# A change to a kernel

A Trainium2 kernel in raw Bass. Each change is traced through the code before it is run; then its result is given, and at the end why.

## The inputs

From the reference program:

~~~python
kernel_name = 'mk_vit_tower_cls_d4_tok_img256_r4_79922d'
~~~

The reference program's inputs, by name, type and shape:

~~~text
x: float32 [64, 128, 64, 3]
cls_tok: float32 [1, 1, 64]
L0_tok_ln0_g: float32 [192]
L0_tok_ln0_b: float32 [192]
L0_tok_ln1_g: float32 [128]
L0_tok_ln1_b: float32 [128]
L0_tok_conv1_w: float32 [128, 128, 5, 3]
L0_tok_conv1_b: float32 [128]
L0_tok_conv2_w: float32 [128, 128, 5, 2]
L0_tok_conv2_b: float32 [128]
L0_tok_conv3_w: float32 [256, 128, 5, 2]
L0_tok_conv3_b: float32 [256]
L0_tok_out_w: float32 [128, 64]
L0_tok_out_b: float32 [64]
L0_attn_W_embed: float32 [3, 192, 64]
L0_attn_b_embed: float32 [3, 192]
L0_attn_W_out: float32 [64, 192]
L0_attn_b_out: float32 [64]
L0_ffn_Wg: float32 [64, 8]
L0_ffn_bg: float32 [8]
L0_ffn_W1: float32 [8, 64, 128]
L0_ffn_b1: float32 [8, 128]
L0_ffn_W2: float32 [8, 128, 64]
L0_ffn_b2: float32 [8, 64]
L1_attn_Wq: float32 [4, 64, 64]
L1_attn_Wk: float32 [4, 64, 64]
L1_attn_Wv: float32 [4, 64, 64]
L1_attn_Wo: float32 [4, 64, 64]
L1_attn_bo: float32 [4, 64]
L1_attn_g1: float32 [4, 64]
L1_attn_b1: float32 [4, 64]
L1_attn_W1: float32 [4, 64, 256]
L1_attn_bf1: float32 [4, 256]
L1_attn_W2: float32 [4, 256, 64]
L1_attn_bf2: float32 [4, 64]
L1_attn_g2: float32 [4, 64]
L1_attn_b2: float32 [4, 64]
L1_ffn_attention_mask: float32 [8, 1, 1, 1024]
L1_ffn_wr: float32 [64, 1]
L1_ffn_br: float32 [1]
L1_ffn_w1: float32 [64, 256]
L1_ffn_b1: float32 [256]
L1_ffn_w2: float32 [256, 64]
L1_ffn_b2: float32 [64]
L2_attn_Wq: float32 [64, 64]
L2_attn_bq: float32 [64]
L2_attn_Wk: float32 [64, 64]
L2_attn_bk: float32 [64]
L2_attn_Wv: float32 [64, 64]
L2_attn_bv: float32 [64]
L2_attn_Wo: float32 [64, 64]
L2_attn_bo: float32 [64]
L2_ffn_ln1_w: float32 [64]
L2_ffn_ln2_w: float32 [64]
L2_ffn_wq: float32 [64, 64]
L2_ffn_wk: float32 [32, 64]
L2_ffn_wv: float32 [32, 64]
L2_ffn_wo: float32 [64, 64]
L2_ffn_router_w: float32 [8, 64]
L2_ffn_w1: float32 [8, 170, 64]
L2_ffn_w2: float32 [8, 64, 170]
L2_ffn_w3: float32 [8, 170, 64]
L3_attn_wq: float32 [1024, 64]
L3_attn_wkv: float32 [128, 64]
L3_attn_wo: float32 [64, 1024]
L3_attn_q_norm_w: float32 [64]
L3_attn_k_norm_w: float32 [64]
L3_ffn_gate_w: float32 [64, 8]
L3_ffn_gate_b: float32 [8]
L3_ffn_w1: float32 [8, 64, 256]
L3_ffn_b1: float32 [8, 256]
L3_ffn_w2: float32 [8, 256, 64]
L3_ffn_b2: float32 [8, 64]
~~~

## The kernel

This version passes the check below. Parts that the changes do not touch are left out, as marked.

~~~python
from contextlib import ExitStack, contextmanager
import numpy as np
import concourse.bass as bass
from concourse import mybir
F32 = mybir.dt.float32
BF16 = mybir.dt.bfloat16
ALU = mybir.AluOpType
ACT = mybir.ActivationFunctionType
AX = mybir.AxisListType.X
P = 128
D = 64
HALVES = 2
# ... lines 13 to 20 left out
BANK = 512
# ... lines 22 to 25 left out
        self.sem, self.base, self.total = handle, CREDIT, 0
# ... lines 27 to 33 left out
class Phase:
    def __init__(self, tower, stack):
        self.tower, self.nc, self.stack = tower, tower.nc, stack
# ... lines 37 to 41 left out
    def ps(self, name, shape=(P, BANK), dtype=F32):
# ... lines 43 to 66 left out
def network(stack, tower, name, extra=None):
# ... lines 68 to 73 left out
def norm_phase(tower, src, dst, eps, center=True, gamma=None, beta=None, clip=None, residual=False, pos=None, loads=(), then=None):
# ... lines 75 to 185 left out
def gated_norm_phase(tower, src, dst, eps, gate, rows_t, top, weighted=False, copy16=None, offset=-1.0, counting=None, center=True,
# ... lines 187 to 195 left out
    with phase(tower) as ph:
        gw, gb = gate["w"], gate["b"]
        spread_ps = [ph.ps(f"spread{r}") for r in range(spread_ring)]
        var_ps, logit_ps, spare_ps = ph.ps("var", (P, 2 * BANK)), ph.ps("logit", (P, 2 * BANK)), ph.ps("spare")
# ... lines 200 to 225 left out
        def variances(t):
            at = BANK * (t % var_ring)
# ... lines 228 to 248 left out
        def by_chunk(ps, k):
            a, b = parts[k]
            return ps[:, BANK * k:BANK * k + slots * (b - a)].rearrange("p (c e) -> p c e", e=slots)
# ... lines 252 to 254 left out
        with nc.Block() as block:
# ... lines 256 to 265 left out
            def _(pe):
# ... lines 267 to 277 left out
                def judge(c):
# ... lines 279 to 282 left out
                    at = BANK * k + slots * (c - early * k)
# ... lines 284 to 303 left out
                def count(k):
# ... lines 305 to 308 left out
                    for x, to in enumerate((var_ps, logit_ps)):
                        mm = pe.matmul(to[:, BANK * k:BANK * k + wide_k], counting[:, x, :],
# ... lines 311 to 517 left out
def mlp_phase(tower, net, func, x, finish, load, experts=None, sum_into=None, store=None):
    nc, ring, span = tower.nc, 4, 2
    hidden_ring, row_ring = 8, 6
    with phase(tower) as ph:
# ... lines 522 to 549 left out
        def half(g):
            return slice(D * g, D * g + D)
        with nc.Block() as block:
# ... lines 553 to 648 left out
            def _(dve):
                def mask(s):
                    x = s // experts.parts
                    for g in range(HALVES):
                        k = HALVES * s + g
                        dve.wait_ge(act_done.sem, act_done.at(k + 1))
                        if g == 0:
                            dve.wait_ge(landed[x % row_ring].sem, landed[x % row_ring].at(32 * (x // row_ring + 1)))
                        dve.tensor_tensor(hid[k % hidden_ring][:], hid[k % hidden_ring][:], row[x % row_ring][:, g, :],
                                          ALU.mult).then_inc(masked.sem, 1)
# ... lines 659 to 674 left out
                for t in range(TILES):
                    for n in range(blocks if by_rows else 0):
                        mask(blocks * t + n)
# ... lines 678 to 722 left out
def small_attention_phase(tower, src, acc, w, causal, out_bias=None):
# ... lines 724 to 728 left out
    with phase(tower) as ph:
# ... lines 730 to 750 left out
        prob_t = [[ph.sb(f"prob_t{r}{g}", [P, BANK]) for g in two] for r in two]
# ... lines 752 to 759 left out
        wide = [ph.ps(f"wide{r}", (P, 2 * BANK)) for r in two]
        t_ps = [ph.ps(f"t{g}") for g in two]
        x_ps, o_ps = ph.ps("x"), ph.ps("o")
        score_ps = [[wide[r][:, BANK * g:BANK * g + BANK] for g in two] for r in two] if causal else [wide]
# ... lines 764 to 776 left out
        scored, peaked, lowered = [ph.counts(HALVES * PAIRS) for _ in range(3)]
# ... lines 778 to 784 left out
        def half(g):
            return slice(D * g, D * g + D)
# ... lines 787 to 810 left out
        ends = o_ps[:, BANK - 2 * P:BANK].rearrange("p (j g h) -> p j g h", g=HALVES, h=HEADS)
        with nc.Block() as block:
# ... lines 813 to 820 left out
            def _(pe):
                def project(t):
                    if causal:
# ... lines 824 to 826 left out
                        pe.matmul(wide[0][:, BANK:BANK + FRONT], wq_turned[:], src[:, front(t)],
# ... lines 828 to 831 left out
                        pe.matmul(wide[1][:, BANK:BANK + FRONT], wk_turned[:], src[:, front(t)],
                                  start=True, stop=True).then_inc(k_made.sem, 1)
                        return
                    at = (t % 2) * BANK
# ... lines 836 to 867 left out
                def score(j):
# ... lines 869 to 872 left out
                    if causal:
# ... lines 874 to 876 left out
                        for g in two:
                            pe.matmul(score_ps[r][g], q[half(g), first(j)],
                                      k_wide[j % RING3][half(g), :, :], start=False, stop=True).then_inc(scored.sem, 1)
                        return
                    for c in two:
                        for g in two:
                            mm = pe.matmul(score_ps[r][g][:, BANK * c:BANK * c + 2 * SEQ], q[half(g), first(j)],
                                           k_wide[j % RING3][half(g), 2 * c:2 * c + 2, :], start=True, stop=True)
                            if c:
                                mm.then_inc(scored.sem, 1)
# ... lines 887 to 962 left out
            def _(pool):
# ... lines 964 to 974 left out
                def widen_keys(j):
                    if j >= RING3:
                        pool.wait_ge(scored.sem, scored.at(HALVES * (j - RING3 + 1)))
# ... lines 978 to 1008 left out
            def _(act):
# ... lines 1010 to 1013 left out
                for t in range(FRONTS):
                    if not causal:
                        act.wait_ge(q_made.sem, q_made.at(t + 1))
                        at = (t % 2) * BANK
# ... lines 1018 to 1061 left out
            def _(dve):
# ... lines 1063 to 1073 left out
                for t in range(FRONTS):
# ... lines 1075 to 1083 left out
                    else:
                        dve.wait_ge(k_made.sem, k_made.at(t + 1))
                        at = (t % 2) * BANK
# ... lines 1087 to 1094 left out
                def lower(j):
                    r = j % depth
                    for g in two:
                        dve.wait_ge(scored.sem, scored.at(HALVES * j + g + 1))
# ... lines 1099 to 1176 left out
HALF_SEQ = P // 2
EARLY, LATE = 0, 1
def shared_front_phase(tower, src, w, keys_t, val, val_pair, end_t, end_row, last_val_t):
# ... lines 1180 to 1182 left out
    with phase(tower) as ph:
# ... lines 1184 to 1199 left out
        kv_ps = [ph.ps(f"kv{r}", (P, 2 * BANK)) for r in two]
# ... lines 1201 to 1214 left out
        def half(g):
            return slice(D * g, D * g + D)
# ... lines 1217 to 1226 left out
        with nc.Block() as block:
            @block.tensor
            def _(pe):
                def keys_values(n):
# ... lines 1231 to 1234 left out
                    for i in range(per):
                        at = (n * per + i) * SEQ
                        for g in two:
                            mm = pe.matmul(kv_ps[n % 2][:, BANK * g + P * i:BANK * g + P * i + P],
# ... lines 1239 to 1244 left out
                for c in two:
                    for g in two:
                        mm = pe.matmul(t_ps[c][32 * g:32 * g + 32, :], lasts(src)[half(g), :],
                                       wq[half(g), BANK * c:BANK * c + BANK], start=True, stop=True)
# ... lines 1249 to 1283 left out
                for t in range(4):
                    for slot in range(4):
                        for r in range(4):
                            for p in two:
                                b = 16 * t + 4 * r + slot
                                at = BANK * (t // 2) + SEQ * (t % 2)
# ... lines 1290 to 1345 left out
            def _(act):
# ... lines 1347 to 1352 left out
                for c in two:
                    ins = act.activation(last_square[:, BANK * c:BANK * c + BANK], t_ps[c][0:BATCHES, :], ACT.Square)
# ... lines 1355 to 1397 left out
            def _(dve):
# ... lines 1399 to 1413 left out
                for c in two:
                    for s, dst in enumerate((last, last_cross)):
                        dve.tensor_tensor(
                            dst[:, BANK * c:BANK * c + BANK].rearrange("p (h d) -> p h d", d=D),
# ... lines 1418 to 1458 left out
def shared_main_phase(tower, src, acc, w, keys_t, val, val_pair, end_t, end_row, last_val_t):
# ... lines 1460 to 1462 left out
    with phase(tower) as ph:
# ... lines 1464 to 1469 left out
        q_t = [ph.sb(f"q_t{r}", [P, 2, MS, HALF_SEQ]) for r in two]
        prob = [[ph.sb(f"prob{r}{ty}", [P, MS, HALF_SEQ * (1 + ty)]) for ty in two] for r in range(ring_p)]
        stat = [ph.sb(f"stat{r}", [P, 2, MS]) for r in two]
        total = [ph.sb(f"total{r}", [P, 2, MS]) for r in two]
        prob_t = [[ph.sb(f"prob_t{r}{ty}", [P, MS * (1 + ty) // 2, P]) for ty in two] for r in two]
        out = [ph.sb(f"out{r}", [P, MS, P]) for r in range(ring_o)]
        end_o = ph.sb("end_o", [P, BATCHES, MS])
        end_x = cross[0][:, 0:BANK].rearrange("p (b m) -> p b m", m=MS)
        y_sb = ph.sb("y_sb", [P, P])
        q_ps = ph.ps("q", (P, 2 * BANK))
        late_ps, early_ps = ph.ps("late", (P, 2 * BANK)), ph.ps("early")
# ... lines 1481 to 1486 left out
        scored, half_scored = ph.counts(2 * BATCHES), ph.counts(BATCHES)
# ... lines 1488 to 1491 left out
        end_spread, end_scaled, end_ready = [ph.counts(1) for _ in range(3)]
        def half(g):
            return slice(D * g, D * g + D)
        def where(n):
            return n // 2, n % 2, PAIRS * (n % 2) + n // 2
        def split(ap):
            return ap.rearrange("p (h s e) -> p h s e", s=2, e=32)
        def heads(ap):
            return ap.rearrange("p (h d) -> p h d", d=D)
        def late(ap):
            return ap.rearrange("p (c k) -> p c k", k=P)
        def early(ap):
            return ap.rearrange("p (c k) -> p c k", k=HALF_SEQ)
        scores = [early(early_ps[:]), late(late_ps[:])]
        def rounds_of(n):
            names = []
            if n + 1 < BATCHES:
                names += [("q0", n + 1), ("q1", n + 1)]
            if n >= 4 and n % 2 == 0:
                names.append(("y", (n - 4) // 2))
            if n >= 1:
                names += [(k, n - 1) for k in ("late0", "late1", "early")]
                if (n - 1) % 8 == 7:
                    names.append(("end", (n - 1) // 8))
            return names
        sequence = [name for n in range(-1, BATCHES + 1) for name in rounds_of(n)]
        sequence.append(("y", PAIRS - 1))
        place_of = {name: (k % 2, k // 2) for k, name in enumerate(sequence)}
        t_made, t_read = [[ph.counts(len(sequence[r::2])) for r in two] for _ in two]
        with nc.Block() as block:
            @block.sync
            def _(sp):
                def pair_values(part):
                    for g in two:
                        for r in two:
                            b = slice(PAIRS * g + 8 * part, PAIRS * g + 8 * part + 8)
                            sp.dma_start(val_pair[half(r), b, half(r)], val[half(0), b, :]).then_inc(
                                paired[part].sem, 16)
                pair_values(0)
                for j in range(PAIRS):
                    if j in (3, 6, 9):
                        pair_values(j // 3)
                    if j >= 3:
                        sp.wait_ge(projected.sem, projected.at(2 * (j - 2)))
                    for g in two:
                        sp.dma_start(swapped[j % 3][half(g), :], src[half(1 - g), j * SEQ:j * SEQ + P]).then_inc(
                            landed[j % 3].sem, 16)
            @block.tensor
            def _(pe):
                def start_round(name):
                    r, k = place_of[name]
                    if k:
                        pe.wait_ge(t_read[r].sem, t_read[r].at(k))
                    return t_ps[r], t_made[r].sem
                def round_copied(name):
                    r, k = place_of[name]
                    pe.wait_ge(t_read[r].sem, t_read[r].at(k + 1))
                def project(n):
                    j, g, _ = where(n)
                    if g == 0:
                        pe.wait_ge(landed[j % 3].sem, landed[j % 3].at(32 * (j // 3 + 1)))
                    if n:
                        pe.wait_ge(squared.sem, squared.at(n))
                        pe.wait_ge(turned.sem, turned.at(2 * n))
                    for c in two:
                        x = src[half(c), j * SEQ:j * SEQ + P] if c == g else swapped[j % 3][half(c), :]
                        mm = pe.matmul(q_ps[:, BANK * c:BANK * c + BANK], x, wq[half(c), BANK * c:BANK * c + BANK],
                                       start=True, stop=True)
                    mm.then_inc(projected.sem, 1)
                def turn_queries(n, c):
                    to, made = start_round((f"q{c}", n))
                    pe.wait_ge(normed.sem, normed.at(n + 1))
                    for i in range(4):
                        m = 4 * c + i
                        mm = pe.transpose(to[:, i * P:(i + 1) * P], rot[n % ring_q][:, m * P:(m + 1) * P],
                                          tower.ident[:])
                    mm.then_inc(made, 1)
                def score(n):
                    _, _, b = where(n)
                    round_copied(("q0", n))
                    round_copied(("q1", n))
                    if n:
# ... lines 1574 to 1581 stand in the diff
                                      start=True, stop=False)
                    def block_of(p, ty, i):
                        q = q_t[n % 2][half(p), ty, 2 * i:2 * i + 2, :].rearrange("p m t -> p (m t)")
                        c, wide = 4 * p + i, HALF_SEQ * (1 + ty)
                        ps = late_ps if ty == LATE else early_ps
                        return pe.matmul(ps[:, c * wide:(c + 1) * wide], q, keys_t[half(p), b, 0:wide],
                                         start=False, stop=i == 3)
                    mask(0, EARLY)
                    mask(1, LATE)
                    for i in range(4):
                        mm = block_of(0, EARLY, i)
                        if i == 3:
                            mm.then_inc(half_scored.sem, 1)
                        block_of(1, LATE, i)
                    mask(0, LATE)
                    block_of(0, LATE, 0)
                    pe.wait_ge(half_scored.sem, half_scored.at(n + 1))
                    mask(1, EARLY)
                    for i in range(4):
                        if i:
                            late_block = block_of(0, LATE, i)
                        early_block = block_of(1, EARLY, i)
                    late_block.then_inc(scored.sem, 1)
                    early_block.then_inc(scored.sem, 1)
                def turn_late(n, c):
                    to, made = start_round((f"late{c}", n))
                    pe.wait_ge(scaled.sem, scaled.at(2 * n + 1))
                    for i in range(4):
                        mm = pe.transpose(to[:, i * P:(i + 1) * P], prob[n % ring_p][LATE][:, 4 * c + i, :],
                                          tower.ident[:])
                    mm.then_inc(made, 1)
                def turn_early(n):
                    to, made = start_round(("early", n))
                    pe.wait_ge(scaled.sem, scaled.at(2 * n + 2))
                    for i in range(4):
                        mm = pe.transpose(to[:, i * P:(i + 1) * P], prob[n % ring_p][EARLY][:, 2 * i:2 * i + 2, :],
                                          tower.ident[:])
                    mm.then_inc(made, 1)
                def mix_late(n):
                    _, _, b = where(n)
                    for c in two:
                        round_copied((f"late{c}", n))
                    if n:
                        pe.wait_ge(o_read.sem, o_read.at(2 * n))
                    by_row = prob_t[n % 2][LATE][:].rearrange("p (i r) t -> p i r t", r=2)
                    for r in two:
                        mm = pe.matmul(o_ps[half(r), :], val[:, b, :], by_row[:, :, r, :], start=True, stop=True)
                    mm.then_inc(o_made.sem, 1)
                def mix_early(n):
                    j, _, b = where(n)
                    round_copied(("early", n))
                    pe.wait_ge(o_read.sem, o_read.at(2 * n + 1))
                    if n % 16 == 0:
                        pe.wait_ge(paired[j // 8].sem, paired[j // 8].at(64))
                    pe.matmul(o_ps[:], val_pair[:, b, :], prob_t[n % 2][EARLY][:], start=True, stop=True).then_inc(
                        o_made.sem, 1)
                def output(j):
                    to, made = start_round(("y", j))
                    pe.wait_ge(o_read.sem, o_read.at(4 * j + 4))
                    for c in range(MS):
                        for g in two:
                            mm = pe.matmul(to[half(g), 0:P], wo[:, c, :], out[(2 * j + g) % ring_o][:, c, :],
                                           start=c == 0, stop=c == MS - 1)
                    mm.then_inc(made, 1)
                def end_round(x):
                    to, made = start_round(("end", x))
                    for i in range(8):
                        n = 8 * x + i
                        _, _, b = where(n)
                        for p in two:
                            mm = pe.matmul(to[half(p), MS * i:MS * i + MS], val[:, b, :],
                                           end_t[:, p, MS * b:MS * b + MS], start=True, stop=True)
                    mm.then_inc(made, 1)
                for n in range(2):
                    project(n)
                turn_queries(0, 0)
                turn_queries(0, 1)
                project(2)
                for n in range(BATCHES + 1):
                    if n < BATCHES:
                        score(n)
                    if n + 1 < BATCHES:
                        turn_queries(n + 1, 0)
                    if n >= 2:
                        mix_early(n - 2)
                    if n + 3 < BATCHES:
                        project(n + 3)
                    if n + 1 < BATCHES:
                        turn_queries(n + 1, 1)
                    if n >= 4 and n % 2 == 0:
                        output((n - 4) // 2)
                    if n >= 1:
                        turn_late(n - 1, 0)
                        turn_late(n - 1, 1)
                        turn_early(n - 1)
                        mix_late(n - 1)
                        if (n - 1) % 8 == 7:
                            end_round((n - 1) // 8)
                mix_early(BATCHES - 1)
                output(PAIRS - 1)
                for r in two:
                    pe.wait_ge(t_read[r].sem, t_read[r].at(len(sequence[r::2])))
                pe.matmul(t_ps[0][:, :], to_half[:], end_row[:], start=True, stop=True).then_inc(end_spread.sem, 1)
                pe.wait_ge(end_ready.sem, end_ready.at(1))
                for m in range(MS):
                    for g in two:
                        mm = pe.matmul(t_ps[1][half(g), 0:PAIRS], wo_end[:, m, :],
# ... lines 1689 to 1691 left out
            def _(pool):
# ... lines 1693 to 1704 left out
                def scale(n, ty):
                    p, wide = prob[n % ring_p][ty], HALF_SEQ * (1 + ty)
                    pool.wait_ge(inverted.sem, inverted.at(n + 1))
                    pool.tensor_tensor(p[:], p[:], total[n % 2][:, ty, :, None].to_broadcast([P, MS, wide]),
# ... lines 1709 to 1718 left out
                for n in range(BATCHES + 1):
                    if n >= 1:
                        for ty in (LATE, EARLY):
                            scale(n - 1, ty)
# ... lines 1723 to 1730 left out
            def _(act):
# ... lines 1732 to 1747 left out
                def copy_queries(n, c):
                    turned_in, read = round_made((f"q{c}", n))
                    if n >= 2:
                        act.wait_ge(scored.sem, scored.at(2 * (n - 1)))
                    act.activation(q_t[n % 2][:, :, 4 * c:4 * c + 4, :],
                                   turned_in[:].rearrange("p (m y t) -> p y m t", y=2, t=HALF_SEQ),
                                   ACT.Copy).then_inc(read, 1)
                def exponentials(n, ty):
                    act.wait_ge(lowered.sem, lowered.at(2 * n + 2 - ty))
                    p = prob[n % ring_p][ty]
                    act.activation(p[:], p[:], ACT.Exp, scale=D ** -0.5).then_inc(exped.sem, 1)
                def copy_late(n, c):
                    turned_in, read = round_made((f"late{c}", n))
                    if n >= 2:
                        act.wait_ge(o_made.sem, o_made.at(2 * (n - 2) + 1))
                    act.activation(prob_t[n % 2][LATE][:, 4 * c:4 * c + 4, :],
                                   turned_in[:].rearrange("p (c t) -> p c t", t=P), ACT.Copy).then_inc(read, 1)
                def copy_early(n):
# ... lines 1766 to 1768 left out
                    act.activation(prob_t[n % 2][EARLY][:], turned_in[:].rearrange("p (c t) -> p c t", t=P),
                                   ACT.Copy).then_inc(read, 1)
                def copy_out(n, ty):
                    act.wait_ge(o_made.sem, o_made.at(2 * n + 2 - ty))
# ... lines 1773 to 1775 left out
                    act.activation(out[n % ring_o][:, :, HALF_SEQ * ty:HALF_SEQ * ty + HALF_SEQ], early(o_ps[:]),
# ... lines 1777 to 1794 left out
                for n in range(BATCHES + 1):
# ... lines 1796 to 1801 left out
                    if n >= 2:
                        copy_out(n - 2, EARLY)
# ... lines 1804 to 1808 left out
                    if n < BATCHES:
                        exponentials(n, LATE)
                    if n >= 1:
                        copy_early(n - 1)
                    if n < BATCHES:
                        exponentials(n, EARLY)
                    if n >= 1:
                        copy_out(n - 1, LATE)
# ... lines 1817 to 1820 left out
                copy_out(BATCHES - 1, EARLY)
                copy_output(PAIRS - 1)
            @block.vector
            def _(dve):
# ... lines 1825 to 1839 left out
                def lower(n, ty):
                    k = 2 * n + 2 - ty
                    if ty == LATE:
                        dve.wait_ge(scored.sem, scored.at(2 * n + 2))
                    dve.tensor_reduce(stat[n % 2][:, ty, :], scores[ty], AX, ALU.max).then_inc(topped.sem, 1)
                    dve.wait_ge(topped.sem, topped.at(k))
                    if n >= ring_p:
                        wait_made(("late1" if ty == LATE else "early", n - ring_p))
                    wide = HALF_SEQ * (1 + ty)
                    dve.tensor_tensor(prob[n % ring_p][ty][:], scores[ty], stat[n % 2][:, ty, :, None].to_broadcast(
                        [P, MS, wide]), ALU.subtract).then_inc(lowered.sem, 1)
                def sums(n):
                    if n >= 2:
                        dve.wait_ge(scaled.sem, scaled.at(2 * (n - 1)))
                    for ty in (LATE, EARLY):
                        dve.wait_ge(exped.sem, exped.at(2 * n + 2 - ty))
                        dve.tensor_reduce(total[n % 2][:, ty, :], prob[n % ring_p][ty][:], AX, ALU.add).then_inc(
# ... lines 1857 to 1861 left out
                for n in range(BATCHES + 1):
                    if n >= 1:
                        sums(n - 1)
                    if n < BATCHES:
                        for ty in (LATE, EARLY):
                            lower(n, ty)
# ... lines 1868 to 1883 left out
def shared_attention(tower, nc, src, acc, w):
    with ExitStack() as stack:
# ... lines 1886 to 1889 left out
        end_t, end_row = keep("shared_end", [P, 2, BANK]), keep("shared_end_row", [D, BANK])
# ... lines 1891 to 1896 left out
def linear_attention_phase(tower, hn, acc, maps, out_bias, v_ends, fresh):
# ... lines 1898 to 1902 left out
    with phase(tower) as ph:
# ... lines 1904 to 1942 left out
        def half(g):
            return slice(D * g, D * g + D)
# ... lines 1945 to 1952 left out
        with nc.Block() as block:
            @block.tensor
            def _(pe):
# ... lines 1956 to 1976 left out
                def turn_keys(t):
# ... lines 1978 to 1980 left out
                    else:
                        pe.transpose(ek_ps[:, TRIO * P:BANK], tower.ident[:], tower.ident[:])
                    for j in range(pairs[t]):
                        pe.transpose(ek_ps[:, j * P:(j + 1) * P], ek[t % 2][:, j, 0:P], tower.ident[:])
                    pe.transpose(ek_ps[0:pairs[t], TRIO * P:BANK], ek[t % 2][:, 0:pairs[t], P],
# ... lines 1986 to 2202 left out
    def __init__(self, tower, acc, bias, spread, weight_rows, finite=False):
        self.acc, self.bias, self.spread, self.weights = acc, bias, spread, weight_rows
        self.tower, self.finite = tower, finite
# ... lines 2206 to 2339 left out
        def half(g):
            return slice(D * g, D * g + D)
# ... lines 2342 to 2462 left out
        mlp_phase(tower, net, ACT.Relu, x, finish, finish.load, Experts(rows_t, 2, marks16=marks16), store=out)
# ... lines 2464 to 2478 left out
def tokenizer_phase(tower, h, column, front, constants):
# ... lines 2480 to 2482 left out
    block_of = half_rows + 2
    with phase(tower) as ph:
# ... lines 2485 to 2494 left out
        conv_in = [[ph.sb(f"in{k}{r}", [P, 2, 8 * n, block_of]) for r in two] for k, n in enumerate(planes_in)]
# ... lines 2496 to 2506 left out
        turned_s = [ph.sb(f"turned{r}", [P, BANK]) for r in two]
        held = ph.sb("held", [P, 1])
        c1_ps, c2_ps = ph.ps("c1", (P, 3 * BANK)), ph.ps("c2", (P, 3 * BANK))
# ... lines 2510 to 2529 left out
        with nc.Block() as block:
# ... lines 2531 to 2630 left out
            def _(pool):
                def clear_edges(k, r):
                    x = conv_in[k][r]
                    for edge in (0, block_of - 1):
                        ins = pool.memset(x[:, :, :, edge:edge + 1], 0.0)
                    ins.then_inc(cleared.sem, 1)
                def differ(k, t):
                    x = rows_of(conv_in[k][t % 2][:])
                    even, odd = x[:, 0, :, 0], x[:, 0, :, 1]
                    pool.tensor_tensor(x[:, 1, :, 0, :, 1:block_of], odd[:, :, :, 0:block_of - 1],
                                       even[:, :, :, 1:block_of], ALU.subtract)
                    pool.tensor_tensor(x[:, 1, :, 1, :, 1:block_of - 1], even[:, :, :, 1:block_of - 1],
                                       odd[:, :, :, 1:block_of - 1], ALU.subtract).then_inc(diffed[k].sem, 1)
                def first_in(t):
                    x = conv_in[0][t % 2]
                    inner = slice(1, block_of - 1)
# ... lines 2647 to 2651 left out
                def second_in(t):
                    x = conv_in[1][t % 2]
                    inner = slice(1, block_of - 1)
# ... lines 2655 to 2958 left out
        def half(g):
            return slice(D * g, D * g + D)
# ... lines 2961 to 3248 left out
def tower_program(nc, dram, out, stages):
    with ExitStack() as stack:
        handles = [nc.alloc_semaphore(name=f"signal{n}") for n in range(SEMAPHORES)]
        tower = Tower(nc, dram, handles)
# ... lines 3253 to 3256 left out
        tower.ident, tower.center, tower.average = [keep(n, [P, P]) for n in ("ident", "center", "average")]
        tower.rank8 = keep("rank8", [P, EXPERTS])
        tower.head_blocks = keep("head_blocks", [P, D])
        tower.spread2 = keep("spread2", [HALVES, P])
        tower.later = keep("later", [P, SEQ], BF16)
        tower.place2, tower.later2 = keep("place2", [P, P], BF16), keep("later2", [P, P], BF16)
        tower.place = keep("place", [P, P], BF16)
        tower.ones = keep("ones", [P, P], BF16)
        tower.banish = keep("banish", [P, EXPERTS, P], BF16)
        columns = keep("columns", [P, len(COLUMNS)])
        eps_cols = keep("eps_cols", [P, 3])
        tower.eps = {1e-5: eps_cols[:, 0:1], 1e-6: eps_cols[:, 1:2], 1.1920929e-07: eps_cols[:, 2:3]}
# ... lines 3269 to 3272 left out
        wide = [early.enter_context(nc.sbuf_tensor(f"wide_{n}", shape, F32)) for n, shape in (
            ("later", [P, SEQ]), ("place", [P, P]), ("banish", [P, EXPERTS, P]), ("place2", [P, P]),
            ("later2", [P, P]))]
# ... lines 3276 to 3280 left out
        rest += list(zip(wide, ("later", "place", "banish", "place2", "later2")))
        narrowed = list(zip((tower.later, tower.place, tower.banish, tower.place2, tower.later2), wide))
# ... lines 3283 to 3355 left out
def lay_out(t):
# ... lines 3357 to 3364 left out
    a["place2"] = np.tile(np.eye(HALF_SEQ), (2, 2))
    row = np.arange(HALF_SEQ)
    a["later2"] = np.tile(np.concatenate([np.zeros((HALF_SEQ, HALF_SEQ)), np.where(
# ... lines 3368 to 3411 left out
~~~

## The check

Each version is built for the chip and then run in the instruction-level simulator with its race detector on. The run must end, and the outputs must be finite and agree with the reference within bounds. A version can fail by a data race, a semaphore race, a deadlock, NaN or inf, wrong values, a read of memory that it has not written, or a refusal by the build. The simulator fills memory that was never written with NaN and refuses most reads of bytes that still belong to an earlier tile.

## Change 1, to the kernel above

~~~diff
--- before.py
+++ after.py
@@ -1574,8 +1574,9 @@
                         pe.wait_ge(lowered.sem, lowered.at(2 * n))
                     def mask(p, ty):
                         if ty == LATE:
-                            pe.matmul(late_ps[:, BANK * p:BANK * p + BANK], tower.place2[half(p), :],
-                                      tower.later2[half(p), None, :].to_broadcast([D, 4, P]), start=True, stop=False)
+                            return pe.matmul(late(late_ps[:])[:, 4 * p:4 * p + 4, HALF_SEQ:P], tower.place2[half(p), :],
+                                             tower.later2[half(p), None, HALF_SEQ:P].to_broadcast([D, 4, HALF_SEQ]),
+                                             start=False, stop=True)
                         else:
                             pe.matmul(early_ps[:, 256 * p:256 * p + 256], tower.place2[half(p), :],
                                       tower.later2[half(p), None, HALF_SEQ:P].to_broadcast([D, 4, HALF_SEQ]),
~~~

### Trace

1. The diff has one hunk, in `score(n)`'s `mask(p, ty)`. The LATE branch targeted `late_ps[:, BANK * p:BANK * p + BANK]` with `start=True, stop=False`. It now targets `late(late_ps[:])[:, 4 * p:4 * p + 4, HALF_SEQ:P]` with `start=False, stop=True`, a moving operand of [D, 4, 64], and a `return`. It touches the two banks of `late_ps`, `tower.place2` and `tower.later2`. No semaphore changes.

2. Is the new operand legal? `late` views `late_ps` as [P, 8, 128]. For p=0 the slice takes blocks 0..3, columns 64..127 of each, which are fp32 columns 64 to 511 of the first bank. For p=1 blocks 4..7 cover columns 576 to 1023, in the second bank. That is 4 x 64 = 256 outputs, matched by the moving [64, 4, 64], and one bank per matmul. The stationary `tower.place2[half(p), :]` is [64, 128] bf16, and the moving operand starts on the same partition half. Nothing here is refused.

3. Does dropping columns 0..63 of each block lose part of the mask? `a["later2"]` is built from `np.concatenate([np.zeros((HALF_SEQ, HALF_SEQ)), np.where(...` . The axis line is omitted, but the EARLY branch already takes `HALF_SEQ:P` as its causal part, so the first 64 columns are zeros. The old matmul added only 0 there. Its other job there was to set fresh contents, which the next steps follow.

4. Which matmuls write `late_ps` in one trip of `score`? In order: `mask(1, LATE)`, `block_of(1, LATE, 0..3)`, `mask(0, LATE)`, `block_of(0, LATE, 0..3)`. `block_of` issues `start=False, stop=i == 3`. With wide = 128, block c = 4p+i lands on columns 128c to 128c+127. Both masks now also pass `start=False`. So no matmul into either bank of `late_ps` has `start=True`.

5. Could some other `start=True` clear those bits? The Trainium skill's PSUM page says the clear covers the 2 KiB bank holding the output, on the quadrants written. The EARLY mask starts in `early_ps`, which is `ph.ps("early")`, a separate bank. `project` starts in `q_ps`, and the transposes, `output` and `end_round` go to `t_ps`. `mix_late` and `mix_early` go to `o_ps`. `scores` reads `late_ps` whole through `late(late_ps[:])`. None of these writes reaches `late_ps`.

6. Trip n=0. The bits hold what the previous phase left. `shared_front_phase` used banks such as `kv_ps`, so bits may be set over old values, in which case the mask adds onto stale numbers. If they are clear, the mask overwrites columns 64..127, sets bits, and `block_of` adds there and overwrites columns 0..63. That case would give the right scores for n=0. The bank placement is in omitted lines, so this trip alone does not decide.

7. Trip n=1. All 1024 columns now carry set bits, since `block_of` wrote every one at n=0. VectorE's reads in `lower(0, LATE)` alter neither data nor bits. The mask adds a second mask onto columns 64..127, and each `block_of` adds batch 1's product onto batch 0's. The bank holds S0+S1 with the mask doubled. At n=16 it holds the sum of 17 score sets; at the last trip, of all BATCHES sets.

8. Does anything downstream undo that? `lower` takes the max of `scores[LATE]`, subtracts it, and `exponentials` applies `Exp` with `D ** -0.5`. Subtracting the row maximum removes a constant per row and head, not the earlier batches' key-dependent scores. Softmax then follows the sum. `prob`, `mix_late` and `copy_out` carry it into `out` and `acc`.

9. Could NaN come earlier? The exponent argument is at most 0 and each sum is at least 1, so the result stays finite unless the stale contents of n=0 are NaN or the mask overflows when repeated. The mask's magnitude is in omitted lines; EARLY adds the same `later2` values finitely once. Nothing printed puts NaN there. A refused accumulation onto earlier contents is possible but is not shown.

10. Ordering: does the change open a race? `score` for n>0 still has `pe.wait_ge(lowered.sem, lowered.at(2 * n))` before the masks, so both reads of `late_ps` for n-1 finish first. `scored` and `half_scored` increments remain on `block_of` matmuls, and counts agree as before. The `return` value is unused. No hang or race follows.

11. Weighing: the accumulation from n=1 onward is certain on every schedule. Stale contents at n=0 are a lesser, possible fault. The forecast is finite, wrong attention outputs.

Verdict before the run: it gives wrong values (chance of passing: 3 in 100).

### Result

The version read memory that it had not written, or went out of bounds.

~~~text
RuntimeError: Attempt to read data for psum tensor p35_late_ps (id: 261) accessed memory that's potentially conflicting with
  - p34_kv1_ps (line 43, 
~~~

## Trying a fix

Steps 4 and 6 found it: no start=True reaches late_ps, so at n=0 an accumulating matmul reads old contents. The message names them: p35_late_ps (id 261) over p34_kv1_ps, line 43; it is cut there. Each block needs a fresh full-width write before its narrow mask is added.

~~~diff
--- before.py
+++ after.py
@@ -1573,8 +1573,8 @@
                     if n:
                         pe.wait_ge(lowered.sem, lowered.at(2 * n))
-                    def mask(p, ty):
+                    def mask(p, ty, i=0):
                         if ty == LATE:
-                            return pe.matmul(late(late_ps[:])[:, 4 * p:4 * p + 4, HALF_SEQ:P], tower.place2[half(p), :],
-                                             tower.later2[half(p), None, HALF_SEQ:P].to_broadcast([D, 4, HALF_SEQ]),
+                            return pe.matmul(late(late_ps[:])[:, 4 * p + i, HALF_SEQ:P], tower.place2[half(p), :],
+                                             tower.later2[half(p), HALF_SEQ:P],
                                              start=False, stop=True)
                         else:
@@ -1587,7 +1587,6 @@
                         ps = late_ps if ty == LATE else early_ps
                         return pe.matmul(ps[:, c * wide:(c + 1) * wide], q, keys_t[half(p), b, 0:wide],
-                                         start=False, stop=i == 3)
+                                         start=ty == LATE, stop=ty == EARLY and i == 3)
                     mask(0, EARLY)
-                    mask(1, LATE)
                     for i in range(4):
                         mm = block_of(0, EARLY, i)
@@ -1595,11 +1594,13 @@
                             mm.then_inc(half_scored.sem, 1)
                         block_of(1, LATE, i)
+                        mask(1, LATE, i)
+                    block_of(0, LATE, 0)
                     mask(0, LATE)
-                    block_of(0, LATE, 0)
                     pe.wait_ge(half_scored.sem, half_scored.at(n + 1))
                     mask(1, EARLY)
                     for i in range(4):
                         if i:
-                            late_block = block_of(0, LATE, i)
+                            block_of(0, LATE, i)
+                            late_block = mask(0, LATE, i)
                         early_block = block_of(1, EARLY, i)
                     late_block.then_inc(scored.sem, 1)
~~~

Each LATE block overwrites its 128 columns with start=True, then its mask adds onto the 64 columns just written, so no stale bit or value enters. A later start clears bits of finished blocks but keeps their data. The last mask carries the scored increment, so counts stay. Each half keeps its own bank. The remaining risk is a build rule on groups whose last matmul is narrower than the first. Chance of passing: 88 in 100.

The patched version passed the check.

The run confirms that a start in every LATE block, with its mask added afterwards, closes the fault; it was not run on a chip. This is a cure. "Each block needs a fresh full-width write" is too strong: by the written-bit rule one start per bank suffices. The patch gives up the change's one mask matmul per half for four, eight a trip instead of two.

## Why change 1 failed

A matmul with `start=False` adds to what the bank holds where the written bits are set, and there it counts as a read of it; the Trainium skill's PSUM page gives the add-or-overwrite rule by written-bit. Before the change, the mask's `start=True` over all 512 columns of each bank came ahead of every accumulation.

A chip would be harmed too: from n=1 each batch's scores would add onto the earlier ones (not run).

The trace in hindsight. Steps 4 and 5 found the real cause. Steps 6, 9 and 11 ranked its effects wrongly. Step 6 named stale contents from `shared_front_phase` and `kv_ps`, then left the trip undecided; step 9 called a refusal possible but not shown; step 11 made the stale contents "a lesser, possible fault". It was assumed that the run would reach n=1.

The check as stated refuses a read of bytes that belong to an earlier tile. `shared_front_phase` allocates a `kv_ps` of (P, 2 * BANK) per ring entry, and `shared_main_phase` takes 2, 2 and 1 banks for `q_ps`, `late_ps` and `early_ps`, and more for `t_ps` and `o_ps`, from the same eight. An overlap was likely, and a refusal at n=0 comes ahead of any wrong sum.

Step 6's clear-bit case needs the bits clear in every column. Step 10 holds: the diff altered no increment. The accumulation of step 7 is a second effect of the same missing start; the patched version lacks it, because each trip starts every LATE block again.

To carry over. When a change removes `start=True` from the first matmul into a PSUM bank, look for another start that covers it, and check the first trip: the simulator refuses an accumulation onto bytes that still belong to an earlier phase's tensor, before wrong sums from later trips can appear.
